# A change to a kernel

A Trainium2 kernel in raw Bass. Each change is traced through the code before it is run; then its result is given, and at the end why.

## The inputs

From the reference program:

~~~python
kernel_name = 'mk_dlrm_tower_d1_rec_r8_291c66'
~~~

The reference program's inputs, by name, type and shape:

~~~text
dense_ctx: float32 [512, 16]
ids: int32 [512, 39]
tbl_0: float32 [12500, 16]
tbl_1: float32 [12500, 16]
tbl_2: float32 [1000, 16]
tbl_3: float32 [1250, 16]
tbl_4: float32 [12500, 16]
tbl_5: float32 [125000, 16]
tbl_6: float32 [1000, 16]
tbl_7: float32 [1250, 16]
tbl_8: float32 [1250, 16]
tbl_9: float32 [1000, 16]
tbl_10: float32 [1250, 16]
tbl_11: float32 [1000, 16]
tbl_12: float32 [12500, 16]
tbl_13: float32 [12500, 16]
tbl_14: float32 [12500, 16]
tbl_15: float32 [1250, 16]
tbl_16: float32 [1000, 16]
tbl_17: float32 [12500, 16]
tbl_18: float32 [1000, 16]
tbl_19: float32 [125000, 16]
tbl_20: float32 [12500, 16]
tbl_21: float32 [1250, 16]
tbl_22: float32 [12500, 16]
tbl_23: float32 [125000, 16]
tbl_24: float32 [125000, 16]
tbl_25: float32 [1250, 16]
tbl_26: float32 [1000, 16]
tbl_27: float32 [1250, 16]
tbl_28: float32 [1000, 16]
tbl_29: float32 [1250, 16]
tbl_30: float32 [125000, 16]
tbl_31: float32 [1250, 16]
tbl_32: float32 [12500, 16]
tbl_33: float32 [125000, 16]
tbl_34: float32 [1000, 16]
tbl_35: float32 [1250, 16]
tbl_36: float32 [125000, 16]
tbl_37: float32 [12500, 16]
tbl_38: float32 [12500, 16]
W_top1: float32 [272, 512]
b_top1: float32 [512]
W_top2: float32 [512, 256]
b_top2: float32 [256]
W_top3: float32 [256, 1]
L0_rec_w0: float32 [39, 39, 128]
L0_rec_w1: float32 [39, 64, 128]
L0_rec_w2: float32 [39, 64, 128]
L0_rec_b0: float32 [128]
L0_rec_b1: float32 [128]
L0_rec_b2: float32 [128]
~~~

## The kernel

This version passes the check below. Lines that stand in the diff are not repeated here, as marked.

~~~python
from contextlib import ExitStack
import numpy as np
import concourse.bass as bass
from concourse import mybir
P = 128
B = 512
F = 39
D = 16
S = 128
HALF = S // 2
DENSE = 16
H1, H2 = 512, 256
NBT = B // P
DC = 4
QPB = D // DC
N = DC * P
# ... lines 17 to 23 stand in the diff
R0_LAST = (len(DELTAS) - (T0 - 1) * DPT) * F
T1 = -(-F // 2)
# ... lines 26 to 35 stand in the diff
L2S = [("L2", g) for g in range(G1)]
# ... lines 37 to 43 stand in the diff
F32 = mybir.dt.float32
# ... lines 45 to 79 stand in the diff
    for t in (2 * g, 2 * g + 1):
        if t < last:
            out.append((t, end if t == last - 1 else full))
    return out
def tower_kernel(nc, ids, tbls, sel, ident, w0a, w0b, w1, w2, biases, wt1, bt1, wt2, bt2, wt3, ctxT, out):
    with ExitStack() as ctx:
        def sb(name, shape, dt=F32):
            return ctx.enter_context(nc.sbuf_tensor(name, shape, dt))
        def psum(name, shape, dt=F32):
            return ctx.enter_context(nc.psum_tensor(name, shape, dt))
        def sem(name):
# ... lines 91 to 97 stand in the diff
        w1_sb = sb("w1_sb", [P, T1, S])
        w2_sb = sb("w2_sb", [P, T1, S])
        high_w = {k: sb(f"high_w_{k}", [P, len(SPLIT[k]), 2, S], F32R) for k in SPLIT}
        low_w = {k: sb(f"low_w_{k}", [P, len(SPLIT[k]), 2, S], F32R) for k in SPLIT}
# ... lines 102 to 120 stand in the diff
        bt1_sb = sb("bt1_sb", [P, H1 // P])
        wt2_sb = sb("wt2_sb", [P, H1 // P, H2])
# ... lines 123 to 137 stand in the diff
        sel_in = sem("sel_in")
        w0_in = sem("w0_in")
        w1_in = sem("w1_in")
        w2_in = sem("w2_in")
        bias_in = sem("bias_in")
        top_in = sem("top_in")
        tile_in = [sem(f"tile_in{t}") for t in range(NBT)]
        gathered = sem("gathered")
        zeroed = sem("zeroed")
        edge_zeroed = sem("edge_zeroed")
        w0_folded = sem("w0_folded")
        high_w_ready = sem("high_w_ready")
        low_w_ready = sem("low_w_ready")
        part0_ready = sem("part0_ready")
        rest_ready = sem("rest_ready")
        part1_ready = sem("part1_ready")
        split = sem("split")
        transposed = sem("transposed")
        xT_ready = sem("xT_ready")
        base_done = sem("base_done")
# ... lines 158 to 175 stand in the diff
        h2_ready = sem("h2_ready")
        y_done = sem("y_done")
        y_ready = sem("y_ready")
        out_written = sem("out_written")
        block = ctx.enter_context(nc.Block())
# ... lines 181 to 196 stand in the diff
                sp.dma_start(w_sb[:, 0:T1 - 1, :],
                             w[0:full1, :].rearrange("(t p) s -> p t s", p=P)).then_inc(s, 16)
                sp.dma_start(w_sb[0:R1_LAST, T1 - 1, :], w[full1:, :]).then_inc(s, 16)
            sp.dma_start(wt1_sb[:, :, :], wt1[0:2 * P, :].rearrange("(t p) n -> p t n", p=P)).then_inc(top_in, 16)
            sp.dma_start(wt1c_sb[:, :], wt1[2 * P:, :]).then_inc(top_in, 16)
            sp.dma_start(bt1_sb[:, :], bt1).then_inc(top_in, 16)
            sp.dma_start(wt2_sb[:, :, :], wt2.rearrange("(t p) n -> p t n", p=P)).then_inc(top_in, 16)
            sp.dma_start(bt2_sb[:, :], bt2).then_inc(top_in, 16)
            sp.dma_start(wt3_sb[:, :], wt3).then_inc(top_in, 16)
# ... lines 206 to 222 stand in the diff
            sp.wait_ge(edge_zeroed, 1)
            for p in range(PIECES):
                spread_piece(0, p)
            store_x0(1)
            with sp.Fori(1, NCH - 1) as i:
                for p in range(PIECES):
                    spread_piece(i, p)
                store_x0(i + 1)
            for p in range(PIECES):
                spread_piece(NCH - 1, p)
            sp.wait_ge(y_ready, 1)
            sp.dma_start(out.rearrange("b o -> o b"), y_sb[:, :]).then_inc(out_written, 16)
# ... lines 235 to 253 stand in the diff
                for n, g in enumerate(SPLIT[kind]):
                    for j, (t, rows) in enumerate(tiles(kind, g)):
                        last = act.activation(high_w[kind][0:rows, n, j, :], w[0:rows, t, :], ACT.Copy)
# ... lines 257 to 270 stand in the diff
                    act.wait_ge(transposed, i)
                act.activation(parts[:, :, 0, :], x0_of(i), ACT.Copy).then_inc(part0_ready, 1)
            def take_part1(i):
# ... lines 274 to 283 stand in the diff
                act.activation(high[0:rows, split_slot(i, kind, g), 0:k, :],
                               prod[0:rows, slot(i, kind, g), 0:k, :], ACT.Copy).then_inc(high_ready, 1)
            def relu0(i):
# ... lines 287 to 293 stand in the diff
                               bias=bias_sb[0:HALF, 0:1]).then_inc(x1_ready, 1)
                act.activation(r01[HALF:S, :], z0[HALF:S, :], ACT.Relu,
                               bias=bias_sb[HALF:S, 0:1]).then_inc(r01_ready, 1)
            def relu1(i):
                act.wait_ge(mm_done, number(i, "L1", G1 - 1))
                if known(i, 1):
                    act.wait_ge(prod_done, number(i, "L2", G1 - 1))
                act.activation(x2[0:HALF, :], z1[HALF:S, :], ACT.Relu,
                               bias=bias_sb[HALF:S, 1:2]).then_inc(x2_ready, 1)
                act.activation(x2[HALF:S, :], z1[HALF:S, :], ACT.Relu,
                               bias=bias_sb[HALF:S, 1:2]).then_inc(x2_ready, 1)
                act.activation(r01[0:HALF, :], z1[0:HALF, :], ACT.Relu,
# ... lines 306 to 311 stand in the diff
                    take_high(i, "L0", g)
                    if g == 1 and not first:
                        relu1(i - 1)
                if first:
                    relu0(i)
                else:
                    for g in range(G1):
# ... lines 319 to 339 stand in the diff
            split_weights("L1", w1_sb)
            act.wait_ge(w2_in, 32)
            split_weights("L2", w2_sb)
# ... lines 343 to 349 stand in the diff
                one_pass(i)
            one_pass(NCH - 1, last=True)
            relu1(NCH - 1)
            for g in range(G1):
                take_high(NCH, "L2", g)
            relu2(NCH - 1)
# ... lines 356 to 369 stand in the diff
                dve.wait_ge(part0_ready, i + 1)
                dve.tensor_tensor(rest[:, :, :], x0_of(i), parts[:, :, 0, :], ALU.subtract).then_inc(rest_ready, 1)
            def take_part2(i):
                dve.wait_ge(part1_ready, i + 1)
                dve.tensor_tensor(parts[:, :, 2, :], rest[:, :, :], parts[:, :, 1, :],
# ... lines 375 to 403 stand in the diff
                    dve.wait_ge(x1_ready, 2 * (i + 1))
                if g % PIECE == 0:
                    dve.wait_ge(spread_in[g // PIECE], 32 * (i + 1))
                free_slot(i, "L1", g)
                dve.tensor_tensor(prod[:, slot(i, "L1", g), :, :], spread[:, 2 * g:2 * g + 2, :],
                                  x1[:, :].unsqueeze(1).to_broadcast([P, 2, N]),
                                  ALU.mult).then_inc(prod_done, 1)
            def product2(i, g):
                if g == 0:
                    dve.wait_ge(x2_ready, 2 * (i + 1))
                free_slot(i + 1, "L2", g)
# ... lines 415 to 428 stand in the diff
                    if first and (kind, g) == L1S[0]:
                        for x in L0S[-LAG:]:
                            take_low(i, *x)
                    if n >= LAG and not (first and order[n - LAG] in L0S[-LAG:]):
                        take_low(i, *order[n - LAG])
                    if kind == "L0":
                        product0(i, g)
                    elif kind == "L2":
# ... lines 437 to 450 stand in the diff
                    for j, (t, rows) in enumerate(tiles(kind, g)):
# ... lines 452 to 460 stand in the diff
                                  ).then_inc(w0_folded, 1)
            split_weights("L0", w0_sb, 1)
            split_weights("L1", w1_sb, 2)
            split_weights("L2", w2_sb, 3)
            take_rest(0)
            take_part2(0)
            one_pass(0, first=True)
            with dve.Fori(1, NCH - 1) as i:
                one_pass(i)
            one_pass(NCH - 1, last=True)
            for g in range(G1 + LAG):
                if g >= LAG:
# ... lines 473 to 514 stand in the diff
                    if kind == "L0":
                        pe.wait_ge(r01_ready, 2 * i - 1)
                    elif kind == "L1":
# ... lines 518 to 536 stand in the diff
                last.then_inc(mm_done, 1)
# ... lines 538 to 563 stand in the diff
            with pe.Fori(1, NCH - 1) as i:
                one_pass(i)
            one_pass(NCH - 1, last=True)
# ... lines 567 to 575 stand in the diff
                pe.matmul(o, wt1_sb[:, 1, cols], logit2[:, :], start=False, stop=True).then_inc(h1_done, 1)
            for m in range(H2 // P):
# ... lines 578 to 601 stand in the diff
    from concourse.bass_utils import run_bass_kernel_spmd
    a = {k: np.asarray(v) for k, v in inputs.items()}
    bf16 = ml_dtypes.bfloat16
# ... lines 605 to 611 stand in the diff
        "ids": a["ids"],
# ... lines 613 to 619 stand in the diff
        "wt1": np.concatenate([wt1[HALF:S], wt1[:HALF], wt1[S:]], axis=0),
        "bt1": a["b_top1"].reshape(-1, P).T,
        "wt2": a["W_top2"],
        "bt2": a["b_top2"].reshape(-1, P).T,
        "wt3": a["W_top3"].reshape(-1, P).T,
        "ctxT": a["dense_ctx"].T,
    }
    for f in range(F):
        arrays[f"tbl_{f}"] = a[f"tbl_{f}"]
    arrays = {f"{k}_dram": np.ascontiguousarray(v) for k, v in arrays.items()}
    nc = bacc.Bacc("TRN2", target_bir_lowering=False, num_devices=1)
    ap = {k: nc.dram_tensor(k, v.shape, mybir.dt.from_np(v.dtype), kind="ExternalInput").ap()
          for k, v in arrays.items()}
    out = nc.dram_tensor("out_dram", (B, 1), F32, kind="ExternalOutput").ap()
    tower_kernel(nc, ap["ids_dram"], [ap[f"tbl_{f}_dram"] for f in range(F)],
                 *[ap[f"{k}_dram"] for k in ("sel", "ident", "w0a", "w0b", "w1", "w2", "biases",
                                             "wt1", "bt1", "wt2", "bt2", "wt3", "ctxT")], out)
    r = run_bass_kernel_spmd(nc, [arrays], core_ids=[0])
    return r.results[0]["out_dram"]
~~~

## The check

Each version is built for the chip and then run in the instruction-level simulator with its race detector on. The run must end, and the outputs must be finite and agree with the reference within bounds. A version can fail by a data race, a semaphore race, a deadlock, NaN or inf, wrong values, a read of memory that it has not written, or a refusal by the build. The simulator fills memory that was never written with NaN and refuses most reads of bytes that still belong to an earlier tile. The race detector takes semaphore waits and drains, with what follows from them, as order. Queue order serves between TensorE's matmuls and transposes, except in the row-tile case below; on another engine it does not order a compute instruction's write after an earlier compute instruction's read, whatever the distance. It also counts as data races, when nothing orders them, two engines on one PSUM bank and 32-partition quadrant, reads included; two matmuls from different row tiles of one tiling mode into one bank and quadrant; and two Pool instructions in which different Q7 cores both read or both write the same 16 partitions, the cores being counted from each operand's start partition. A wait on an engine's compute instruction covers its earlier compute instructions. Most reads of SBUF or PSUM bytes last written under another tensor's name are refused, padding included.

## Change 1, to the kernel above

~~~diff
--- before.py
+++ after.py
@@ -17,7 +17,7 @@
 NCH = NBT * QPB
 PARTS = 3
 SR = PARTS * F
-DELTAS = list(range(1, (F + 1) // 2)) + [0]
+DELTAS = list(range((F + 1) // 2))
 DPT = P // F
 T0 = -(-len(DELTAS) // DPT)
 R0 = DPT * F
@@ -26,10 +26,8 @@
 R1_LAST = (F - (T1 - 1) * 2) * HALF
 G0 = T0 // 2 + T0 % 2
 G1 = T1 // 2
-NSEL = 1 + T0
 RING = 4
-HRING = 2
-BC = 2
+HRING = 3
 LAG = 2
 L0S = [("L0", g) for g in range(G0)]
 L1S = [("L1", g) for g in range(G1)]
@@ -37,7 +35,10 @@
 FIRST, EVERY = L0S + L1S, L0S + L2S + L1S
 PIECE = 2
 PIECES = G1 // PIECE
-SPLIT = {"L0": (1,), "L2": (0, 3, 6, 9), "L1": (2, 5, 7)}
+DVE_LOW = {"L0": (1,), "L2": (2, 7), "L1": (2, 7)}
+POOL_LOW = {"L0": (0, 3), "L2": (0, 4, 6, 9), "L1": (1, 4, 5, 6)}
+SPLIT = {k: tuple(sorted(DVE_LOW[k] + POOL_LOW[k])) for k in POOL_LOW}
+GATHERS = {1: range(0, 3), 2: range(3, 7), 3: range(7, 11)}
 ALU = mybir.AluOpType
 ACT = mybir.ActivationFunctionType
 AX = mybir.AxisListType
@@ -45,35 +46,33 @@
 F32R = mybir.dt.float32r
 BF16 = mybir.dt.bfloat16
 I32 = mybir.dt.int32
-def is_split(kind, g):
-    return g in SPLIT[kind]
 def known(i, least):
     return not isinstance(i, int) or i >= least
-def number(i, kind, g, split_only=False):
-    def count(groups):
-        return sum(1 for x in groups if is_split(*x) or not split_only)
+def all_of(i):
+    return FIRST if isinstance(i, int) and i == 0 else L2S if isinstance(i, int) and i == NCH else EVERY
+def among(groups, which):
+    return [(k, g) for k, g in groups if which is None or g in which[k]]
+def number(i, kind, g, which=None):
+    at = among(all_of(i), which).index((kind, g)) + 1
     if isinstance(i, int) and i == 0:
-        return count(FIRST[:FIRST.index((kind, g)) + 1])
-    order = L2S if isinstance(i, int) and i == NCH else EVERY
-    return (i - 1) * count(EVERY) + count(FIRST) + count(order[:order.index((kind, g)) + 1])
-def before(i, kind, g, back, split_only=False):
-    def some(groups):
-        return [x for x in groups if is_split(*x) or not split_only]
-    order = FIRST if isinstance(i, int) and i == 0 else L2S if isinstance(i, int) and i == NCH else EVERY
-    at = some(order).index((kind, g)) - back
+        return at
+    return (i - 1) * len(among(EVERY, which)) + len(among(FIRST, which)) + at
+def before(i, kind, g, back, which=None):
+    order = among(all_of(i), which)
+    at = order.index((kind, g)) - back
     if at >= 0:
-        return (i, *some(order)[at])
+        return (i, *order[at])
     if not known(i, 1):
         return None
-    assert some(FIRST)[at] == some(EVERY)[at]
-    return (i - 1, *some(EVERY)[at])
+    assert among(FIRST, which)[at] == among(EVERY, which)[at]
+    return (i - 1, *among(EVERY, which)[at])
 def slot(i, kind, g):
     return (number(i if isinstance(i, int) else 1, kind, g) - 1) % RING
 def split_slot(i, kind, g):
-    return (number(i if isinstance(i, int) else 1, kind, g, True) - 1) % HRING
-assert len(EVERY) % RING == 0 and G0 % BC == 0 and T1 % 2 == 0 and G1 % PIECE == 0
-assert sum(is_split(*x) for x in EVERY) % HRING == 0
-assert not any(is_split(*x) for x in EVERY[-LAG:])
+    return (number(i if isinstance(i, int) else 1, kind, g, SPLIT) - 1) % HRING
+assert len(EVERY) % RING == 0 and T1 % 2 == 0 and G1 % PIECE == 0
+assert len(among(EVERY, SPLIT)) % HRING == 0
+assert not among(EVERY[-LAG:], DVE_LOW)
 def tiles(kind, g):
     out = []
     last, full, end = (T0, R0, R0_LAST) if kind == "L0" else (T1, P, R1_LAST)
@@ -91,7 +90,7 @@
             return ctx.enter_context(nc.semaphore(name))
         ids_sb = sb("ids_sb", [P, NBT, F], I32)
         emb = sb("emb", [P, NBT, F, D])
-        sel_sb = sb("sel_sb", [SR, NSEL, P], BF16)
+        sel_sb = sb("sel_sb", [SR, R0], BF16)
         ident_sb = sb("ident_sb", [P, P], BF16)
         w0_sb = sb("w0_sb", [R0, T0, S])
         w0m_sb = sb("w0m_sb", [R0, T0, S])
@@ -102,19 +101,19 @@
         bias_sb = sb("bias_sb", [S, 3])
         rest = sb("rest", [P, DC, F])
         parts = sb("parts", [P, DC, PARTS, F], BF16)
-        xT = sb("xT", [SR, 2, N], BF16)
-        x0rep = sb("x0rep", [R0, N])
+        xT = sb("xT", [SR, N], BF16)
+        x0rows = sb("x0rows", [2 * F, N])
+        spread0 = sb("spread0", [P, 2 * G0, N])
         spread = sb("spread", [P, T1, N])
-        x0_dram = nc.dram_tensor("x0_rows", [NCH, F, N], F32, kind="Internal")
-        x1 = sb("x1", [P, N])
-        x2 = sb("x2", [P, N])
+        x0_dram = nc.dram_tensor("x0_rows", [2 * F, N], F32, kind="Internal")
         prod = sb("prod", [P, RING, 2, N])
         high = sb("high", [P, HRING, 2, N], F32R)
         low = sb("low", [P, HRING, 2, N], F32R)
         r01 = sb("r01", [P, N])
         r2 = sb("r2", [P, N])
-        acc01 = sb("acc01", [P, NBT, N])
-        acc2 = sb("acc2", [P, NBT, N])
+        fold = sb("fold", [P, N // 2])
+        logit01 = sb("logit01", [P, B])
+        logit2 = sb("logit2", [P, B])
         ctx_sb = sb("ctx_sb", [DENSE, B])
         wt1_sb = sb("wt1_sb", [P, 2, H1])
         wt1c_sb = sb("wt1c_sb", [DENSE, H1])
@@ -123,15 +122,15 @@
         bt2_sb = sb("bt2_sb", [P, H2 // P])
         wt3_sb = sb("wt3_sb", [P, H2 // P])
         y_sb = sb("y_sb", [1, B])
-        logit01, logit2 = spread[:, 0, :], spread[:, 1, :]
-        h1 = spread[:, 2:2 + H1 // P, :]
-        h2 = spread[:, 2 + H1 // P:2 + H1 // P + H2 // P, :]
-        bc = psum("bc", [P, BC, 2, N])
+        h1 = spread[:, 0:H1 // P, :]
+        h2 = spread[:, H1 // P:H1 // P + H2 // P, :]
+        base = psum("base", [P, N])
+        x1 = psum("x1", [P, N])
+        x2 = psum("x2", [P, N])
         z0 = psum("z0", [P, N])
         z1 = psum("z1", [P, N])
         z2 = psum("z2", [P, N])
-        aux = psum("aux", [P, N])
-        auxT = aux[:, :].bitcast(BF16)
+        turned = psum("turned", [P, N], BF16)
         def x0_of(i):
             return emb[:, bass.ds(i // QPB, 1), :, bass.ds((i % QPB) * DC, DC)].rearrange("p a f d -> p (a d) f")
         ids_in = sem("ids_in")
@@ -158,18 +157,18 @@
         x0_ready = sem("x0_ready")
         x0_stored = sem("x0_stored")
         spread_in = [sem(f"spread_in{p}") for p in range(PIECES)]
-        spread_done = sem("spread_done")
+        spread0_in = sem("spread0_in")
         prod_done = sem("prod_done")
         high_ready = sem("high_ready")
-        low_ready = sem("low_ready")
+        dve_low = sem("dve_low")
+        pool_low = sem("pool_low")
         mm_done = sem("mm_done")
         x1_ready = sem("x1_ready")
         x2_ready = sem("x2_ready")
         r01_ready = sem("r01_ready")
         r2_ready = sem("r2_ready")
-        r01_added = sem("r01_added")
-        r2_added = sem("r2_added")
-        logits_ready = sem("logits_ready")
+        r01_free = sem("r01_free")
+        r2_free = sem("r2_free")
         h1_done = sem("h1_done")
         h1_ready = sem("h1_ready")
         h2_done = sem("h2_done")
@@ -181,16 +180,17 @@
         @block.sync
         def _(sp):
             sp.dma_start(ids_sb[:, :, :], ids.rearrange("(t p) f -> p t f", p=P)).then_inc(ids_in, 16)
-            sp.dma_start(sel_sb[:, :, :], sel).then_inc(sel_in, 16)
+            sp.dma_start(sel_sb[:, :], sel).then_inc(sel_in, 16)
             sp.dma_start(ident_sb[:, :], ident).then_inc(sel_in, 16)
             full0 = (T0 - 1) * R0
+            sp.wait_ge(zeroed, 1)
             sp.dma_start(w0_sb[:, 0:T0 - 1, :],
                          w0a[0:full0, :].rearrange("(t p) s -> p t s", p=R0)).then_inc(w0_in, 16)
             sp.dma_start(w0_sb[0:R0_LAST, T0 - 1, :], w0a[full0:, :]).then_inc(w0_in, 16)
-            sp.dma_start(w0m_sb[:, 0:T0 - 1, :],
-                         w0b[0:full0, :].rearrange("(t p) s -> p t s", p=R0)).then_inc(w0_in, 16)
-            sp.wait_ge(zeroed, 1)
-            sp.dma_start(w0m_sb[0:R0_LAST - F, T0 - 1, :], w0b[full0:, :]).then_inc(w0_in, 16)
+            sp.dma_start(w0m_sb[F:R0, 0, :], w0b[0:R0 - F, :]).then_inc(w0_in, 16)
+            sp.dma_start(w0m_sb[:, 1:T0 - 1, :],
+                         w0b[R0 - F:full0 - F, :].rearrange("(t p) s -> p t s", p=R0)).then_inc(w0_in, 16)
+            sp.dma_start(w0m_sb[0:R0_LAST, T0 - 1, :], w0b[full0 - F:, :]).then_inc(w0_in, 16)
             sp.dma_start(bias_sb[:, :], biases).then_inc(bias_in, 16)
             full1 = (T1 - 1) * P
             for w, w_sb, s in ((w1, w1_sb, w1_in), (w2, w2_sb, w2_in)):
@@ -206,17 +206,25 @@
             sp.dma_start(ctx_sb[:, :], ctxT).then_inc(top_in, 16)
             def store_x0(i):
                 sp.wait_ge(x0_ready, i + 1)
-                sp.dma_start(x0_dram[bass.ds(i, 1), :, :].rearrange("a f n -> (a f) n"),
-                             x0rep[0:F, :]).then_inc(x0_stored, 16)
+                if known(i, 1):
+                    for p in range(PIECES):
+                        sp.wait_ge(spread_in[p], 32 * i)
+                sp.dma_start(x0_dram[:, :], x0rows[:, :]).then_inc(x0_stored, 16)
+                sp.wait_ge(x0_stored, 16 * (i + 1))
+                if known(i, 1):
+                    sp.wait_ge(prod_done, number(i - 1, "L0", G0 - 1))
+                for j in range(DPT):
+                    many = len(range(j, len(DELTAS), DPT))
+                    row = x0_dram[j:j + F, :]
+                    src = bass.AP(row.tensor, row.offset, [[N, F], [DPT * N, many], [1, N]])
+                    sp.dma_start(spread0[j * F:(j + 1) * F, 0:many, :], src).then_inc(spread0_in, 16)
             def spread_piece(i, p):
                 if known(i, 1):
                     sp.wait_ge(prod_done, number(i, "L2", PIECE * (p + 1) - 1))
-                if p == 0:
-                    sp.wait_ge(x0_stored, 16 * (i + 1))
                 for half in range(2):
                     t = 2 * PIECE * p
                     many = len(range(2 * t + half, min(F, 2 * t + 4 * PIECE), 2))
-                    src = x0_dram[bass.ds(i, 1), bass.ds(2 * t + half, many, 2), :].rearrange("a f n -> (a f) n")
+                    src = x0_dram[bass.ds(2 * t + half, many, 2), :]
                     sp.dma_start(spread[half * HALF:(half + 1) * HALF, t:t + many, :],
                                  src.unsqueeze(0).to_broadcast([HALF, many, N])).then_inc(spread_in[p], 16)
             store_x0(0)
@@ -235,19 +243,74 @@
             sp.wait_ge(out_written, 16)
         @block.gpsimd
         def _(pool):
-            pool.memset(w0m_sb[:, T0 - 1, :], 0.0).then_inc(zeroed, 1)
+            pool.memset(w0m_sb[:, 0, :], 0.0).then_inc(zeroed, 1)
             pool.wait_ge(zeroed, 1)
             pool.memset(spread[HALF:P, T1 - 1, :], 0.0).then_inc(edge_zeroed, 1)
             pool.wait_ge(edge_zeroed, 1)
             pool.wait_ge(ids_in, 16)
-            for t in range(NBT):
-                for f in range(F):
-                    pool.indirect_dma_start(
-                        out=emb[:, t, f, :], out_offset=None, in_=tbls[f],
-                        in_offset=bass.IndirectOffsetOnAxis(ap=ids_sb[:, t, f:f + 1], axis=0),
-                    ).then_inc(tile_in[t], 16)
+            def gather(t, f):
+                pool.indirect_dma_start(
+                    out=emb[:, t, f, :], out_offset=None, in_=tbls[f],
+                    in_offset=bass.IndirectOffsetOnAxis(ap=ids_sb[:, t, f:f + 1], axis=0),
+                ).then_inc(tile_in[t], 16)
+            def tell_gathered(t):
                 pool.wait_ge(tile_in[t], 16 * F)
                 pool.sem_inc(gathered, 1)
+            def take_low(i, kind, g):
+                if g not in POOL_LOW[kind]:
+                    return
+                pool.wait_ge(high_ready, number(i, kind, g, SPLIT))
+                old = before(i, kind, g, HRING, SPLIT)
+                if old:
+                    pool.wait_ge(mm_done, number(*old))
+                k, rows = len(tiles(kind, g)), tiles(kind, g)[0][1]
+                h = split_slot(i, kind, g)
+                pool.tensor_tensor(low[0:rows, h, 0:k, :], prod[0:rows, slot(i, kind, g), 0:k, :],
+                                   high[0:rows, h, 0:k, :].bitcast(F32), ALU.subtract).then_inc(pool_low, 1)
+            def add(i, r, logit, free):
+                half, sample = N // 2, logit[:, bass.ds((i // QPB) * P, P)]
+                pool.tensor_tensor(fold[:, :], r[:, 0:half], r[:, half:N], ALU.add)
+                pool.tensor_tensor(fold[:, 0:P], fold[:, 0:P], fold[:, P:half], ALU.add)
+                pool.tensor_tensor(sample, sample, fold[:, 0:P], ALU.add).then_inc(free, 1)
+            def add01(i):
+                pool.wait_ge(r01_ready, 2 * (i + 1))
+                add(i, r01, logit01, r01_free)
+            def add2(i):
+                pool.wait_ge(r2_ready, i + 1)
+                add(i, r2, logit2, r2_free)
+            def one_pass(i, first=False):
+                share = [t for t in GATHERS if isinstance(i, int) and i in GATHERS[t]]
+                todo = []
+                for t in share:
+                    n, m = i - GATHERS[t][0], len(GATHERS[t])
+                    todo = [(t, f) for f in range(F * n // m, F * (n + 1) // m)]
+                for t in GATHERS:
+                    if isinstance(i, int) and i == GATHERS[t][-1] + 1:
+                        tell_gathered(t)
+                for kind, g in all_of(i):
+                    take_low(i, kind, g)
+                    if todo:
+                        gather(*todo.pop(0))
+                    if (kind, g) == ("L0", 2) and not first:
+                        add01(i - 1)
+                    if (kind, g) == ("L1", 4) and not first:
+                        add2(i - 1)
+                assert not todo
+            pool.memset(logit01[:, :], 0.0).then_inc(r01_free, 1)
+            pool.memset(logit2[:, :], 0.0).then_inc(r2_free, 1)
+            for f in range(F):
+                gather(0, f)
+            tell_gathered(0)
+            one_pass(0, first=True)
+            ends = GATHERS[NBT - 1][-1] + 2
+            for i in range(1, ends):
+                one_pass(i)
+            with pool.Fori(ends, NCH) as i:
+                one_pass(i)
+            for g in range(G1):
+                take_low(NCH, "L2", g)
+            add01(NCH - 1)
+            add2(NCH - 1)
         @block.scalar
         def _(act):
             def split_weights(kind, w):
@@ -257,14 +320,12 @@
                 last.then_inc(high_w_ready, 1)
             def take_xT(i):
                 act.wait_ge(transposed, i + 1)
-                act.activation(xT[:, bass.ds(i % 2, 1), :].rearrange("p a n -> p (a n)"), auxT[0:SR, 0:N],
-                               ACT.Copy).then_inc(xT_ready, 1)
-            def take_base(i):
+                act.activation(xT[:, :], turned[0:SR, :], ACT.Copy).then_inc(xT_ready, 1)
+            def take_rows(i):
                 act.wait_ge(base_done, i + 1)
                 if known(i, 1):
-                    act.wait_ge(prod_done, number(i - 1, "L0", G0 - 1))
                     act.wait_ge(x0_stored, 16 * i)
-                act.activation(x0rep[:, :], aux[0:R0, :], ACT.Copy).then_inc(x0_ready, 1)
+                act.activation(x0rows[:, :], base[0:2 * F, :], ACT.Copy).then_inc(x0_ready, 1)
             def take_part0(i):
                 act.wait_ge(gathered, (i // QPB) + 1)
                 if known(i, 1):
@@ -274,10 +335,10 @@
                 act.wait_ge(rest_ready, i + 1)
                 act.activation(parts[:, :, 1, :], rest[:, :, :], ACT.Copy).then_inc(part1_ready, 1)
             def take_high(i, kind, g):
-                if not is_split(kind, g):
+                if g not in SPLIT[kind]:
                     return
                 act.wait_ge(prod_done, number(i, kind, g))
-                old = before(i, kind, g, HRING, True)
+                old = before(i, kind, g, HRING, SPLIT)
                 if old:
                     act.wait_ge(mm_done, number(*old))
                 k, rows = len(tiles(kind, g)), tiles(kind, g)[0][1]
@@ -287,7 +348,7 @@
                 act.wait_ge(mm_done, number(i, "L0", G0 - 1))
                 if known(i, 1):
                     act.wait_ge(prod_done, number(i - 1, "L1", G1 - 1))
-                    act.wait_ge(r01_added, i)
+                    act.wait_ge(r01_free, i + 1)
                 act.activation(x1[0:HALF, :], z0[0:HALF, :], ACT.Relu,
                                bias=bias_sb[0:HALF, 0:1]).then_inc(x1_ready, 1)
                 act.activation(x1[HALF:S, :], z0[0:HALF, :], ACT.Relu,
@@ -306,6 +367,7 @@
                                bias=bias_sb[0:HALF, 1:2]).then_inc(r01_ready, 1)
             def relu2(i):
                 act.wait_ge(mm_done, number(i + 1, "L2", G1 - 1))
+                act.wait_ge(r2_free, i + 1)
                 act.activation(r2[:, :], z2[:, :], ACT.Relu, bias=bias_sb[:, 2:3]).then_inc(r2_ready, 1)
             def one_pass(i, first=False, last=False):
                 for g in range(G0):
@@ -319,21 +381,27 @@
                         take_high(i, "L2", g)
                         if g == 2:
                             relu0(i)
-                        if g == 4 and not last:
+                        if last:
+                            continue
+                        if g == 0:
                             take_part0(i + 1)
-                        if g == 6 and not last:
+                        if g == 3:
                             take_part1(i + 1)
+                        if g == 6:
+                            take_xT(i + 1)
+                        if g == 9:
+                            take_rows(i + 1)
+                if first:
+                    take_part0(i + 1)
+                    take_part1(i + 1)
                 for g in range(G1):
-                    if first and g == 0:
-                        take_part0(i + 1)
-                        take_part1(i + 1)
                     take_high(i, "L1", g)
-                    if g == 2 and not first:
+                    if first and g == 3:
+                        take_xT(i + 1)
+                    if first and g == 6:
+                        take_rows(i + 1)
+                    if not first and g == 2:
                         relu2(i - 1)
-                    if g == 4 and not last:
-                        take_xT(i + 1)
-                    if g == 6 and not last:
-                        take_base(i + 1)
             act.wait_ge(w0_folded, T0)
             split_weights("L0", w0_sb)
             act.wait_ge(w1_in, 32)
@@ -343,7 +411,7 @@
             take_part0(0)
             take_part1(0)
             take_xT(0)
-            take_base(0)
+            take_rows(0)
             act.wait_ge(bias_in, 16)
             one_pass(0, first=True)
             with act.Fori(1, NCH - 1) as i:
@@ -356,14 +424,14 @@
             act.wait_ge(top_in, 16 * 7)
             for m in range(H1 // P):
                 act.wait_ge(h1_done, m + 1)
-                act.activation(h1[:, m, :], bc[:, m // 2, m % 2, :], ACT.Relu,
+                act.activation(h1[:, m, :], (z0, z1, z2, x1)[m][:, :], ACT.Relu,
                                bias=bt1_sb[:, m:m + 1]).then_inc(h1_ready, 1)
             for m in range(H2 // P):
                 act.wait_ge(h2_done, m + 1)
-                act.activation(h2[:, m, :], (z0, z1)[m][:, :], ACT.Relu,
+                act.activation(h2[:, m, :], (x2, base)[m][:, :], ACT.Relu,
                                bias=bt2_sb[:, m:m + 1]).then_inc(h2_ready, 1)
             act.wait_ge(y_done, 1)
-            act.activation(y_sb[:, :], z2[0:1, :], ACT.Copy).then_inc(y_ready, 1)
+            act.activation(y_sb[:, :], z0[0:1, :], ACT.Copy).then_inc(y_ready, 1)
         @block.vector
         def _(dve):
             def take_rest(i):
@@ -375,29 +443,33 @@
                                   ALU.subtract).then_inc(split, 1)
             def free_slot(i, kind, g):
                 old = before(i, kind, g, RING)
-                if old and is_split(*old[1:]):
-                    dve.wait_ge(low_ready, number(*old, True))
-                elif old:
-                    dve.wait_ge(mm_done, number(*old))
+                if old:
+                    _, k, at = old
+                    if at in DVE_LOW[k]:
+                        dve.wait_ge(dve_low, number(*old, DVE_LOW))
+                    elif at in POOL_LOW[k]:
+                        dve.wait_ge(pool_low, number(*old, POOL_LOW))
+                    else:
+                        dve.wait_ge(mm_done, number(*old))
             def take_low(i, kind, g):
-                if not is_split(kind, g):
+                if g not in DVE_LOW[kind]:
                     return
-                dve.wait_ge(high_ready, number(i, kind, g, True))
-                old = before(i, kind, g, HRING, True)
+                dve.wait_ge(high_ready, number(i, kind, g, SPLIT))
+                old = before(i, kind, g, HRING, SPLIT)
                 if old:
                     dve.wait_ge(mm_done, number(*old))
                 k, rows = len(tiles(kind, g)), tiles(kind, g)[0][1]
                 h = split_slot(i, kind, g)
                 dve.tensor_tensor(low[0:rows, h, 0:k, :], prod[0:rows, slot(i, kind, g), 0:k, :],
-                                  high[0:rows, h, 0:k, :].bitcast(F32), ALU.subtract).then_inc(low_ready, 1)
+                                  high[0:rows, h, 0:k, :].bitcast(F32), ALU.subtract).then_inc(dve_low, 1)
             def product0(i, g):
-                dve.wait_ge(spread_done, i * G0 + g + 1)
                 if g == 0:
                     dve.wait_ge(x0_ready, i + 1)
+                    dve.wait_ge(spread0_in, 16 * DPT * (i + 1))
                 free_slot(i, "L0", g)
                 k, rows = len(tiles("L0", g)), tiles("L0", g)[0][1]
-                dve.tensor_tensor(prod[0:rows, slot(i, "L0", g), 0:k, :], bc[0:rows, g % BC, 0:k, :],
-                                  x0rep[0:rows, :].unsqueeze(1).to_broadcast([rows, k, N]),
+                dve.tensor_tensor(prod[0:rows, slot(i, "L0", g), 0:k, :], spread0[0:rows, 2 * g:2 * g + k, :],
+                                  base[0:rows, :].unsqueeze(1).to_broadcast([rows, k, N]),
                                   ALU.mult).then_inc(prod_done, 1)
             def product1(i, g):
                 if g == 0:
@@ -415,14 +487,6 @@
                 dve.tensor_tensor(prod[:, slot(i + 1, "L2", g), :, :], spread[:, 2 * g:2 * g + 2, :],
                                   x2[:, :].unsqueeze(1).to_broadcast([P, 2, N]),
                                   ALU.mult).then_inc(prod_done, 1)
-            def add01(i):
-                dve.wait_ge(r01_ready, 2 * (i + 1))
-                a = acc01[:, bass.ds(i // QPB, 1), :].rearrange("p a n -> p (a n)")
-                dve.tensor_tensor(a, a, r01[:, :], ALU.add).then_inc(r01_added, 1)
-            def add2(i):
-                dve.wait_ge(r2_ready, i + 1)
-                a = acc2[:, bass.ds(i // QPB, 1), :].rearrange("p a n -> p (a n)")
-                dve.tensor_tensor(a, a, r2[:, :], ALU.add).then_inc(r2_added, 1)
             def one_pass(i, first=False, last=False):
                 order = FIRST if first else EVERY
                 for n, (kind, g) in enumerate(order):
@@ -437,14 +501,10 @@
                         product2(i - 1, g)
                     else:
                         product1(i, g)
-                    if (kind, g) == ("L2", 1):
-                        add01(i - 1)
-                    if (kind, g) == (("L1", 0) if first else ("L2", 4)) and not last:
+                    if (kind, g) == (("L1", 0) if first else ("L2", 1)) and not last:
                         take_rest(i + 1)
-                    if (kind, g) == (("L1", 1) if first else ("L2", 7)) and not last:
+                    if (kind, g) == (("L1", 1) if first else ("L2", 4)) and not last:
                         take_part2(i + 1)
-                    if (kind, g) == ("L1", 6) and not first:
-                        add2(i - 1)
             def split_weights(kind, w, done):
                 dve.wait_ge(high_w_ready, done)
                 for n, g in enumerate(SPLIT[kind]):
@@ -452,9 +512,7 @@
                         last = dve.tensor_tensor(low_w[kind][0:rows, n, j, :], w[0:rows, t, :],
                                                  high_w[kind][0:rows, n, j, :].bitcast(F32), ALU.subtract)
                 last.then_inc(low_w_ready, 1)
-            dve.memset(acc01[:, :, :], 0.0)
-            dve.memset(acc2[:, :, :], 0.0)
-            dve.wait_ge(w0_in, 16 * 4)
+            dve.wait_ge(w0_in, 16 * 5)
             for t in range(T0):
                 r = R0_LAST if t == T0 - 1 else R0
                 dve.tensor_tensor(w0_sb[0:r, t, :], w0_sb[0:r, t, :], w0m_sb[0:r, t, :], ALU.add
@@ -473,42 +531,22 @@
                     take_low(NCH, "L2", g - LAG)
                 if g < G1:
                     product2(NCH - 1, g)
-                if g == 1:
-                    add01(NCH - 1)
-            dve.wait_ge(r01_added, NCH)
-            dve.tensor_reduce(logit01.rearrange("p (t b) -> p t b", b=P),
-                              acc01[:, :, :].rearrange("p t (d b) -> p t b d", d=DC), AX.X, ALU.add
-                              ).then_inc(logits_ready, 1)
-            add2(NCH - 1)
-            dve.wait_ge(r2_added, NCH)
-            dve.tensor_reduce(logit2.rearrange("p (t b) -> p t b", b=P),
-                              acc2[:, :, :].rearrange("p t (d b) -> p t b d", d=DC), AX.X, ALU.add
-                              ).then_inc(logits_ready, 1)
         @block.tensor
         def _(pe):
             def turn(i):
                 pe.wait_ge(split, i + 1)
                 if known(i, 1):
-                    pe.wait_ge(x0_ready, i)
+                    pe.wait_ge(xT_ready, i)
                 for d in range(DC):
-                    last = pe.transpose(auxT[0:SR, d * P:(d + 1) * P],
+                    last = pe.transpose(turned[0:SR, d * P:(d + 1) * P],
                                         parts[:, d, :, :].rearrange("p a f -> p (a f)"), ident_sb[:, :])
                 last.then_inc(transposed, 1)
-            def chosen(i, m, rows, dst):
-                return pe.matmul(dst, sel_sb[:, m, 0:rows],
-                                 xT[:, bass.ds(i % 2, 1), :].rearrange("p a n -> p (a n)"), start=True, stop=True)
-            def base(i):
+            def make_base(i):
                 pe.wait_ge(xT_ready, i + 1)
-                chosen(i, 0, R0, aux[0:R0, :]).then_inc(base_done, 1)
-            def spread_rows(i, g):
-                if g < BC:
-                    if known(i, 1):
-                        pe.wait_ge(prod_done, number(i - 1, "L0", G0 - BC + g))
-                else:
-                    pe.wait_ge(prod_done, number(i, "L0", g - BC))
-                for j, (t, rows) in enumerate(tiles("L0", g)):
-                    last = chosen(i, 1 + t, rows, bc[0:rows, g % BC, j, :])
-                last.then_inc(spread_done, 1)
+                if known(i, 1):
+                    pe.wait_ge(x0_ready, i)
+                    pe.wait_ge(prod_done, number(i - 1, "L0", G0 - 1))
+                pe.matmul(base[0:R0, :], sel_sb[:, :], xT[:, :], start=True, stop=True).then_inc(base_done, 1)
             def sum_group(i, kind, g):
                 z, w = {"L0": (z0, w0_sb), "L1": (z1, w1_sb), "L2": (z2, w2_sb)}[kind]
                 if g == 0 and known(i, 1):
@@ -518,19 +556,22 @@
                         pe.wait_ge(r01_ready, 2 * i)
                 count = T0 if kind == "L0" else T1
                 rows_of = tiles(kind, g)
-                if not is_split(kind, g):
+                if g not in SPLIT[kind]:
                     pe.wait_ge(prod_done, number(i, kind, g))
                     for j, (t, rows) in enumerate(rows_of):
                         last = pe.matmul(z[:, :], w[0:rows, t, :], prod[0:rows, slot(i, kind, g), j, :],
                                          start=(t == 0), stop=(t == count - 1))
                 else:
                     n, h = SPLIT[kind].index(g), split_slot(i, kind, g)
-                    pe.wait_ge(high_ready, number(i, kind, g, True))
+                    pe.wait_ge(high_ready, number(i, kind, g, SPLIT))
                     for j, (t, rows) in enumerate(rows_of):
                         for v in (high_w, low_w):
                             pe.matmul(z[:, :], v[kind][0:rows, n, j, :], high[0:rows, h, j, :],
                                       start=(t == 0 and v is high_w), stop=False)
-                    pe.wait_ge(low_ready, number(i, kind, g, True))
+                    if g in DVE_LOW[kind]:
+                        pe.wait_ge(dve_low, number(i, kind, g, DVE_LOW))
+                    else:
+                        pe.wait_ge(pool_low, number(i, kind, g, POOL_LOW))
                     for j, (t, rows) in enumerate(rows_of):
                         last = pe.matmul(z[:, :], high_w[kind][0:rows, n, j, :], low[0:rows, h, j, :],
                                          start=False, stop=(t == count - 1))
@@ -538,26 +579,22 @@
             def one_pass(i, first=False, last=False):
                 for g in range(G0):
                     sum_group(i, "L0", g)
-                    if g + BC < G0:
-                        spread_rows(i, g + BC)
                 if not first:
                     for g in range(G1):
                         sum_group(i, "L2", g)
+                        if g == 3 and not last:
+                            turn(i + 1)
+                        if g == 6 and not last:
+                            make_base(i + 1)
                 for g in range(G1):
                     sum_group(i, "L1", g)
-                    if last:
-                        continue
-                    if g == 1:
+                    if first and g == 1:
                         turn(i + 1)
-                    if g == 3:
-                        base(i + 1)
-                    if g in (4, 5):
-                        spread_rows(i + 1, g - 4)
+                    if first and g == 3:
+                        make_base(i + 1)
             pe.wait_ge(sel_in, 32)
             turn(0)
-            base(0)
-            for g in range(BC):
-                spread_rows(0, g)
+            make_base(0)
             pe.wait_ge(w0_folded, T0)
             pe.wait_ge(low_w_ready, 3)
             one_pass(0, first=True)
@@ -567,9 +604,10 @@
             for g in range(G1):
                 sum_group(NCH, "L2", g)
             pe.wait_ge(top_in, 16 * 7)
-            pe.wait_ge(logits_ready, 2)
+            pe.wait_ge(r01_free, NCH + 1)
+            pe.wait_ge(r2_free, NCH + 1)
             for m in range(H1 // P):
-                o = bc[:, m // 2, m % 2, :]
+                o = (z0, z1, z2, x1)[m][:, :]
                 cols = slice(m * P, (m + 1) * P)
                 pe.matmul(o, wt1c_sb[:, cols], ctx_sb[:, :], start=True, stop=False)
                 pe.matmul(o, wt1_sb[:, 0, cols], logit01[:, :], start=False, stop=False)
@@ -578,24 +616,16 @@
                 for k in range(H1 // P):
                     if m == 0:
                         pe.wait_ge(h1_ready, k + 1)
-                    last = pe.matmul((z0, z1)[m][:, :], wt2_sb[:, k, m * P:(m + 1) * P], h1[:, k, :],
+                    last = pe.matmul((x2, base)[m][:, :], wt2_sb[:, k, m * P:(m + 1) * P], h1[:, k, :],
                                      start=(k == 0), stop=(k == H1 // P - 1))
                 last.then_inc(h2_done, 1)
             for k in range(H2 // P):
                 pe.wait_ge(h2_ready, k + 1)
-                last = pe.matmul(z2[0:1, :], wt3_sb[:, k:k + 1], h2[:, k, :],
+                last = pe.matmul(z0[0:1, :], wt3_sb[:, k:k + 1], h2[:, k, :],
                                  start=(k == 0), stop=(k == H2 // P - 1))
             last.then_inc(y_done, 1)
 def selection(bf16):
-    take = np.zeros((NSEL, P), np.int64)
-    take[0, :] = np.arange(P) % F
-    for t in range(T0):
-        for j in range(DPT):
-            n = t * DPT + j
-            if n < len(DELTAS):
-                take[1 + t, j * F:(j + 1) * F] = (np.arange(F) + DELTAS[n]) % F
-    rows = np.arange(SR) % F
-    return (rows[:, None, None] == take[None, :, :]).astype(bf16)
+    return (np.arange(SR)[:, None] % F == np.arange(R0)[None, :] % F).astype(bf16)
 def kernel(**inputs):
     import ml_dtypes
     import concourse.bacc as bacc
@@ -605,7 +635,6 @@
     fields = np.arange(F)
     h_of = np.concatenate([fields for _ in DELTAS])
     k_of = np.concatenate([(fields + d) % F for d in DELTAS])
-    mirrored = (len(DELTAS) - 1) * F
     swap = np.concatenate([np.arange(HALF, S), np.arange(HALF)])
     wt1 = a["W_top1"]
     arrays = {
@@ -613,7 +642,7 @@
         "sel": selection(bf16),
         "ident": np.eye(P).astype(bf16),
         "w0a": a["L0_rec_w0"][h_of, k_of],
-        "w0b": a["L0_rec_w0"][k_of, h_of][:mirrored],
+        "w0b": a["L0_rec_w0"][k_of, h_of][F:],
         "w1": a["L0_rec_w1"].reshape(F * HALF, S)[:, swap],
         "w2": a["L0_rec_w2"].reshape(F * HALF, S),
         "biases": np.stack([a["L0_rec_b0"], a["L0_rec_b1"][swap], a["L0_rec_b2"]], axis=1),
~~~

### Trace

1. The hunks in order.
   - Constants: `DELTAS` starts at 0, `HRING` goes 2 to 3, `SPLIT` is divided into `DVE_LOW` and `POOL_LOW`, and `GATHERS` is new.
   - Helpers: `number`, `before` and `split_slot` are rewritten with `which`.
   - SBUF: `xT` and `sel_sb` shrink. `x0rows`, `spread0`, `fold`, `logit01` and `logit2` are new. `acc01`, `acc2` and `x0rep` go.
   - PSUM: `base`, `x1`, `x2`, `z0`, `z1`, `z2` and `turned`. `bc` and `aux` go.
   - Semaphores: `spread0_in`, `dve_low`, `pool_low`, `r01_free` and `r2_free`.
   - SP: the order of the `w0m` loads and `store_x0` change; `spread0` loads are added.
   - Pool: gathers are spread over passes; `take_low`, `add01` and `add2` move in.
   - ACT: `take_rows` and new places for the chunk preparation.
   - DVE: `product0` reads `spread0` and `base`; the accumulations and reductions go.
   - PE: one `make_base` replaces the spreading matmuls; the head uses other banks.
   - Host: `selection` and `w0b`.

2. Shapes. `DELTAS` has 20 entries, DPT=3, T0=7, R0=117, R0_LAST=78, G0=4, T1=20, G1=10, PIECES=5. For `spread0`, j=0 and 1 give 7 columns and j=2 gives 6. The highest DRAM row is 1+38+18=57, inside 78. Group L0 3 has the single tile t=6 with 78 rows, exactly the rows that j=0 and 1 fill. Row j*39+f, column t holds field (f+3t+j) mod 39, which is the delta order of `k_of`. Values fit.

3. Weights. `w0b[F:]` has 741 rows: 78 go to `w0m_sb[F:R0, 0, :]`, 585=5*117 to the middle, and 78 to the last tile. The memset zeroes column 0 and SP waits `zeroed` before the DMA over it. DVE waits 16*5, the number of `w0_in` DMAs. Closed.

4. Space. PSUM is six 2 KiB tensors and one of 1 KiB, within 16 KiB. SBUF sums to about 191 KiB: `spread` 40,960, split weights 30,720, `high` and `low` 24,576, `w1_sb` and `w2_sb` 20,480, `spread0` and `prod` 16,384 each, the rest about 46,500 bytes. That is below the roughly 208 KiB usable. `product0` has one PSUM input, `base`, and Pool's operands are all SBUF, so the placements are legal.

5. Rings. FIRST has 14 entries and EVERY 24; for i>=1 the slot modulo 4 is the same in every pass. Split counts are 9 and 15, both multiples of 3. `before` for L0 0 at i=1 lands on L1 6 of pass 0 under either list. DVE and Pool both write `low`, each after `mm_done` of the group three splits earlier. Closed.

6. Could the cross-engine chain hang? In pass i ACT does part 0 at L2 0, DVE `take_rest` at L2 1, ACT part 1 at 3, DVE `take_part2` at 4, PE `turn` after 3, ACT `take_xT` at 6, PE `make_base` after 6, ACT `take_rows` at 9. Apart from `turn`, no step listed requires a later product than its own place supplies: `take_high` at L2 9 needs `mm_done` of L2 4, for instance; `turn`, after L2 3, waits for DVE's work after product L2 4, but that product's slot waits `pool_low` of L2 0, not a later PE group. Pool's `add01(i-1)` at L0 2 needs `relu1(i-1)`, issued by ACT at L0 1. Gathers for tile 1 end in pass 2, are announced at pass 3, and `take_part0(4)` runs in pass 3. No cycle.

7. DRAM reuse. `store_x0(i)` overwrites `x0_dram`. Reads by the pieces are covered by `sp.wait_ge(spread_in[p], 32 * i)`. Reads by the `spread0` loads of i-1 are covered because `x0_ready` follows `base_done`, which follows `prod_done` of L0 3, whose first product waited `spread0_in`. Closed.

8. PSUM banks. `base`: ACT reads it, then `x0_ready` lets DVE read, and `make_base` waits `x0_ready` and `prod_done`. `x1`: `relu0(i)` waits `prod_done` of L1 9 at i-1. `turned`: PE waits `xT_ready`. The head's banks follow the last products through `r2_free`. No two engines overlap in these.

9. Pool's `add` is three instructions: the first writes `fold[:, :]`, the second is `pool.tensor_tensor(fold[:, 0:P], fold[:, 0:P], fold[:, P:half], ALU.add)`, the third reads `fold[:, 0:P]` and increments `free`. No wait stands between them. The second reads bytes the first wrote, on one queue of an engine other than TensorE. Each core keeps to its own partitions, so silicon may well be sound there: the Trainium skill (GPSIMD Engine Reference) states that completion does not hold back the next Pool instruction, but that each core finishes its share first. The check, however, counts waits and drains as order. This is already suspicious.

10. Is `fold` protected between successive adds? Middle trip: `add01(i-1)` is followed by `add2(i-1)`, which waits `r2_ready`. ACT passed `act.wait_ge(r01_free, i + 1)` in `relu0(i)` before `relu2(i-1)`, and i+1 counts the memset and adds 0 to i-1, so `add01(i-1)` is done. Then `add01(i)` waits `r01_ready`; `relu1(i)` needs `mm_done` of L1 9, PE waited `pool_low` for L1 6, and Pool issued that after `add2(i-1)` at L1 4. Covered.

11. Last trip. After the loop Pool runs `take_low(NCH, "L2", g)`, then `add01(NCH - 1)`, then `add2(NCH - 1)`. `add2(15)` waits `r2_ready` 16, set by `relu2(15)`. That needs `r2_free` 16, which is the memset plus `add2(0..14)`, and `mm_done` of the trailing L2 9. PE's last Pool dependence is `pool_low` for L2 9, issued before `add01(15)`. Who waits on `r01_free` 17 before `add2(15)`? Only PE, in `pe.wait_ge(r01_free, NCH + 1)`, before the head. Nothing reaches back to Pool. So the first instruction of `add2(15)` writes all of `fold` with no wait after the third instruction of `add01(15)` read `fold[:, 0:P]`. This is a write after an earlier read on Pool, which queue order does not cover under the check's rule.

12. The logit memsets close: `pool_low` of pass 0 covers them before `add01(0)`. The `logit01` slices are likewise ordered by step 10.

13. Weighing. Shapes, space, rings, DRAM reuse and progress hold. The `fold` buffer is left without order: read after write inside every `add`, and certainly write after read between the last `add01` and `add2`. Values would probably be right on the machine, so the forecast is a report by the race detector, a data race on `fold`, met inside the first `add01` if the unfenced read counts, and otherwise at the tail.

Verdict before the run: it fails with a data race (chance of passing: 10 in 100).

### Result

The version failed with a data race.

~~~text
RaceCondition: Single-core race (core 0)
READ(fold) without proper synchronization with prior op WRITE(fold) which is Pool instruction #72, but this READ is only synchronized with Pool instructions through #64.
Prior Instruction I-374 :  PL TensorTensor wait:S[r01_ready]>=2 out=[dt.float32@fold_set:[[256, 128], [1, 256]]] in=[dt.float32@r01_set:[[512, 128], [1, 256]], dt.float32@r01_set+256:[[512, 128], [1, 256]]] op=AluOpType.add 
Current Instruction I-375 :  PL TensorTensor out=[dt.float32@fold_set:[[256, 128], [1, 128]]] in=[dt.float32@fold_set:[[256, 128], [1, 128]], dt.float32@fold_set+128:[[256, 128], [1, 128]]] op=AluOpType.add 
~~~

## Trying a fix

Step 9 found this fault: the message's I-375, the second `tensor_tensor` of `add`, reads `fold`, which I-374, Pool instruction #72, wrote, with Pool synchronized only through #64. The third repeats the slip, and step 11 names the tail's write after read; the repair orders all three.

~~~diff
--- before.py
+++ after.py
@@ -170,4 +170,5 @@
         r01_free = sem("r01_free")
         r2_free = sem("r2_free")
+        folded = sem("folded")
         h1_done = sem("h1_done")
         h1_ready = sem("h1_ready")
@@ -268,15 +269,19 @@
                 pool.tensor_tensor(low[0:rows, h, 0:k, :], prod[0:rows, slot(i, kind, g), 0:k, :],
                                    high[0:rows, h, 0:k, :].bitcast(F32), ALU.subtract).then_inc(pool_low, 1)
-            def add(i, r, logit, free):
+            def add(i, r, logit, free, at):
                 half, sample = N // 2, logit[:, bass.ds((i // QPB) * P, P)]
-                pool.tensor_tensor(fold[:, :], r[:, 0:half], r[:, half:N], ALU.add)
-                pool.tensor_tensor(fold[:, 0:P], fold[:, 0:P], fold[:, P:half], ALU.add)
+                pool.tensor_tensor(fold[:, :], r[:, 0:half], r[:, half:N], ALU.add).then_inc(folded, 1)
+                pool.wait_ge(folded, at + 1)
+                pool.tensor_tensor(fold[:, 0:P], fold[:, 0:P], fold[:, P:half], ALU.add).then_inc(folded, 1)
+                pool.wait_ge(folded, at + 2)
                 pool.tensor_tensor(sample, sample, fold[:, 0:P], ALU.add).then_inc(free, 1)
             def add01(i):
                 pool.wait_ge(r01_ready, 2 * (i + 1))
-                add(i, r01, logit01, r01_free)
+                pool.wait_ge(r2_free, i + 1)
+                add(i, r01, logit01, r01_free, 4 * i)
             def add2(i):
                 pool.wait_ge(r2_ready, i + 1)
-                add(i, r2, logit2, r2_free)
+                pool.wait_ge(r01_free, i + 2)
+                add(i, r2, logit2, r2_free, 4 * i + 2)
             def one_pass(i, first=False):
                 share = [t for t in GATHERS if isinstance(i, int) and i in GATHERS[t]]
~~~

Each `add` raises `folded` twice, and the adds alternate, so the bases `4 * i` and `4 * i + 2` match, up to 64 in all. `r2_free` at `i + 1` and `r01_free` at `i + 2` count the memset and the adds already issued, so neither wait can block, and they close the tail. The main risk is a second race that this early report hid, in the DRAM staging or among left-out lines; the printed orders found no such gap. Chance of passing: 84 in 100.

The patched version passed the check.

The check confirms that the `folded` waits clear the reported race; the patched version was not run on a chip. This cures the fault and keeps the work on Pool. The forecast's "neither wait can block" holds against deadlock only: at the tail `add2(15)` now stands still until `add01(15)` has completed, an overlap given up. In the printed code `r2_free` at `i + 1` repeats order that step 10's chain already gives. No run tested either added free wait alone.

## Why change 1 failed

The check's rule, seen in the message, decides the case: queue order on Pool does not order this read after the write of the instruction before it. Before the change each accumulation was one DVE instruction, and `dve.wait_ge(r01_added, NCH)` and `dve.wait_ge(r2_added, NCH)` stood before the reductions.

On a chip the case is unclear. All operands start at partition 0, so each core reads what it wrote. The Trainium skill (GPSIMD Engine Reference) states the stale read for a different core.

The trace in hindsight. The forecast was right, and step 9 decided it with the missing wait between the first two instructions of `add`. Step 13's condition "if the unfenced read counts" is settled: it counts, and it is met in the first `add01`. Step 9's view that silicon "may well be sound" stays untested.

Step 11's fault at the tail holds against the printed waits, but the failing run stopped before reaching it. The patched version closes it with `pool.wait_ge(r01_free, i + 2)`.

To carry over. When a reduction moves to Pool as several instructions over one scratch tensor, check that a semaphore wait or a drain, directly or through a chain of waits, orders each read of the scratch after the write it needs and each rewrite after the last read. A wait on a later Pool compute instruction covers the earlier compute instructions too. Neighbouring places in Pool's queue do not give that order in this check.
